# A change to a kernel

A Trainium2 kernel in raw Bass. Each change is traced through the code before it is run; then its result is given, and at the end why.

## The inputs

From the reference program:

~~~python
kernel_name = 'mk_decoder_postln_d2_seqx_r8_7b1a79'
~~~

The reference program's inputs, by name, type and shape:

~~~text
x: float32 [32, 128, 128]
ctx_1024: float32 [32, 77, 128]
fside_Bx16xSxS2_0: float32 [32, 16, 128, 77]
fside_SxS2_0: float32 [128, 77]
mask_BxS2_bf0: bool [32, 77]
L0_attn_wq: float32 [128, 128]
L0_attn_wk: float32 [128, 128]
L0_attn_wv: float32 [128, 128]
L0_attn_wo: float32 [128, 128]
L0_xattn_Wq1: float32 [8, 128, 16]
L0_xattn_Wk1: float32 [8, 128, 16]
L0_xattn_Wv1: float32 [8, 128, 16]
L0_xattn_Wo1: float32 [128, 128]
L0_xattn_Wq2: float32 [8, 128, 16]
L0_xattn_Wk2: float32 [8, 128, 16]
L0_xattn_Wv2: float32 [8, 128, 16]
L0_xattn_Wo2: float32 [128, 128]
L0_xattn_E1: float32 [64, 128]
L0_xattn_D1: float32 [128, 64]
L0_xattn_E2: float32 [64, 128]
L0_xattn_D2: float32 [128, 64]
L0_xattn_g1: float32 [128]
L0_xattn_b1: float32 [128]
L0_xattn_g2: float32 [128]
L0_xattn_b2: float32 [128]
L0_xattn_g3: float32 [128]
L0_xattn_b3: float32 [128]
L0_ffn_router_w: float32 [8, 128]
L0_ffn_router_bias: float32 [8]
L0_ffn_sw1: float32 [128, 256]
L0_ffn_sw3: float32 [128, 256]
L0_ffn_sw2: float32 [256, 128]
L0_ffn_ew1: float32 [8, 128, 128]
L0_ffn_ew2: float32 [8, 128, 128]
L1_attn_ln_w: float32 [128]
L1_attn_ln_b: float32 [128]
L1_attn_W_in: float32 [128, 512]
L1_attn_conv_w: float32 [256, 1, 4]
L1_attn_conv_b: float32 [256]
L1_attn_W_xproj: float32 [256, 40]
L1_attn_W_dt: float32 [8, 256]
L1_attn_b_dt: float32 [256]
L1_attn_A_log: float32 [256, 16]
L1_attn_D_param: float32 [256]
L1_attn_W_out: float32 [256, 128]
L1_xattn_Wq: float32 [128, 128]
L1_xattn_bq: float32 [128]
L1_xattn_Wk: float32 [128, 128]
L1_xattn_bk: float32 [128]
L1_xattn_Wv: float32 [128, 128]
L1_xattn_bv: float32 [128]
L1_xattn_Wo: float32 [128, 128]
L1_xattn_bo: float32 [128]
L1_ffn_gate_W: float32 [8, 128]
L1_ffn_W_gate: float32 [8, 512, 128]
L1_ffn_W_up: float32 [8, 512, 128]
L1_ffn_W_down: float32 [8, 128, 512]
~~~

## The kernel

This version passes the check below. Parts that the changes do not touch are left out, as marked.

~~~python
from contextlib import ExitStack
import concourse.bass as bass
import numpy as np
from concourse import mybir
F32 = mybir.dt.float32
BF16 = mybir.dt.bfloat16
ALU = mybir.AluOpType
ACT = mybir.ActivationFunctionType
AX_X = mybir.AxisListType.X
P = 128
B = 32
D = 128
GB = 4
NG = B // GB
T = GB * P
# ... lines 16 to 22 left out
    def sb(self, name, shape, dt=F32, ctx=None):
        return (ctx or self.ctx).enter_context(self.nc.sbuf_tensor(name, shape, dt))
# ... lines 25 to 41 left out
        ins = nc.vector.bn_stats(ln["st"][:, b, :], src[:, b, :])
    dve.drain()
    for b in range(GB):
        ins = nc.vector.bn_aggr(ln["mv"][:, b, :], ln["st"][:, b, :])
# ... lines 46 to 54 left out
        ins = nc.vector.tensor_scalar(out[:, b, :], src[:, b, :], ln["mv"][:, b, 0:1], ln["rs"][:, b:b + 1],
                                      ALU.subtract, ALU.mult)
# ... lines 57 to 60 left out
        ins = nc.vector.scalar_tensor_tensor(out[:, b, :], src[:, b, :], ln["mv"][:, b, 0:1], ln["rs"][:, b:b + 1].to_broadcast([P, D]),
                                             ALU.subtract, ALU.mult)
    ins.then_inc(done, 1)
LN_SEMS = "st mv lv rs"
def pipeline(eng, slot, shift, n, setup, early, prepare, step, end):
    def body(g, par, left):
        for i in range(shift, n):
            step(g, par, i, left)
            for name, stage in prepare.items():
                if left and slot[name] == i:
                    stage(g + 1, 1 - par)
            for name, stage in early.items():
                if left == 2 and slot[name] == i:
                    stage(g + 2, par)
        for i in range(shift):
            if left:
                step(g + 1, 1 - par, i, left)
            for name, stage in end.items():
                if slot[name] == i:
                    stage(g, par)
    setup()
    for stages, g in ((early, 0), (prepare, 0), (early, 1)):
        for stage in stages.values():
            stage(g, g)
    for i in range(shift):
        step(0, 0, i, 2)
    with eng.Fori(0, NG // 2 - 1) as k:
        body(k * 2, 0, 2)
        body(k * 2 + 1, 1, 2)
    body(NG - 2, 0, 1)
    body(NG - 1, 1, 0)
def attention(c, tag, cross, W, wsem, wcount, xsem=None, loads=None):
    nc, X, PS = c.nc, c.X, c.PS
# ... lines 94 to 99 left out
    s = c.sems(tag, "xs xTp xT kp rot q k bd vp v z s_ready mx ma d e sm rr ex rTp ptp pt o_ready oT yp yr y2 xw cs cTp cT am rc amg " + LN_SEMS)
    ctx = ExitStack()
    sb = lambda n, sh, dt=F32: c.sb(tag + n, sh, dt, ctx)
# ... lines 103 to 120 left out
    if cross:
        bqm = sb("bqm", [D, 4])
        XB = sb("XB", [P, GB, D])
        Cs = sb("Cs", [S2, GB, D])
# ... lines 125 to 129 left out
    AUX, OUT = 7, 6
    def bank(i, rows=P, n=512):
        return PS[0:rows, i, 0:n]
# ... lines 133 to 143 left out
    with nc.Block() as block:
        @block.sync
        def _(sp):
            if loads is not None:
                loads(sp)
            if cross:
                sp.dma_start(Cs[:, :, :], c.dram["ctx"][:, 0:GB, :]).then_inc(s["cs"], 16)
                with sp.Fori(1, NG) as g:
                    sp.wait_ge(s["cTp"], g)
                    sp.dma_start(Cs[:, :, :], c.dram["ctx"][:, bass.ds(g * GB, GB), :]).then_inc(s["cs"], 16)
        @block.gpsimd
        def _(pool):
            def rows(g):
                nc.gpsimd.tensor_copy(Xs[:, :, :], group(c, g)).then_inc(s["xs"], 1)
            def keys(g, par):
                if cross:
                    nc.gpsimd.tensor_tensor(am[:, par], padr[:, bass.ds(g * GB, GB), :], am8[:, :].rearrange("p (o k) -> p o k", o=1).to_broadcast([P, GB, S2]), ALU.add).then_inc(s["amg"], 1)
# ... lines 161 to 165 left out
                for j in range(HG):
                    nc.gpsimd.tensor_tensor(flat(BD[:, par, j]), flat(kT[:, :, :]), W["hmask"][:, j:j + 1].to_broadcast([D, GB * KL]), ALU.mult).then_inc(s["bd"], 1)
# ... lines 168 to 170 left out
            def prelude():
# ... lines 172 to 178 left out
                if cross:
                    nc.gpsimd.tensor_scalar(am8[:, :], W["amask"][:, :], float(np.sqrt(DH)), 0.0, ALU.mult, ALU.add).then_inc(s["am"], 1)
                    nc.gpsimd.tensor_scalar(padr[:, :, :], W["pad"][:, :, :], -BIG, 0.0, ALU.mult, ALU.add).then_inc(s["am"], 1)
                    nc.gpsimd.tensor_tensor(bqm[:, :], W["gmask"][:, :], W["bq"][:, :].to_broadcast([D, 4]), ALU.mult).then_inc(s["am"], 1)
# ... lines 183 to 188 left out
            def body(g, par, left):
# ... lines 190 to 194 left out
                if cross:
                    nc.gpsimd.tensor_tensor(XB[:, :, :], group(c, g), W["bo"][:, :].rearrange("p (o d) -> p o d", o=1).to_broadcast([P, GB, D]), ALU.add).then_inc(s["y2"], 1)
                pool.wait_ge(s["rr"], g + 1)
                nc.gpsimd.tensor_tensor(rx[:, :, :].rearrange("p b (h d) -> p (b h) d", d=DH), rr[:, :].rearrange("p (m o) -> p m o", o=1).to_broadcast([P, GB * H, DH]),
                                        one[:, :].rearrange("p (m o) -> p m o", o=1).to_broadcast([P, GB * H, DH]), ALU.mult).then_inc(s["ex"], 1)
# ... lines 200 to 202 left out
        def _(act):
            def exps(g, u):
                act.wait_ge(s["d"], g * UN + u + 1)
                nc.scalar.activation(E[:, u % 2], DD[:, u % 2], ACT.Exp, scale=SCALE).then_inc(s["e"], 1)
            def x_transposed(g):
                act.wait_ge(s["xTp"], g + 1)
                nc.scalar.copy(xT[:, :], bank(AUX)).then_inc(s["xT"], 1)
            def values(g, par):
                act.wait_ge(s["vp"], g + 1)
                nc.scalar.copy(V[:, par].rearrange("p m (j c) -> p m j c", c=32 + DH)[:, :, :, 0:DH], bank(AUX).rearrange("p (m j d) -> p m j d", j=HG, d=DH)).then_inc(s["v"], 1)
            def context(g):
                act.wait_ge(s["cTp"], g + 1)
                nc.scalar.copy(flat(cT[:, :, :]), bank(AUX, D, GB * S2)).then_inc(s["cT"], 1)
            def keys(g):
                act.wait_ge(s["kp"], g * 2 + 1)
                act.wait_ge(s["bd"], g * HG)
                nc.scalar.activation(flat(kT[:, :, :]), bank(AUX, D, GB * S2), ACT.Identity, bias=W["bk"][:, 0:1]).then_inc(s["k"], 1)
# ... lines 220 to 224 left out
            def first_keys():
                act.wait_ge(s["kp"], 1)
                nc.scalar.activation(flat(kT[:, :, :]), bank(AUX, D, GB * S2), ACT.Identity, bias=W["bk"][:, 0:1]).then_inc(s["k"], 1)
            def slot(g, u, left):
                act.wait_ge(s["ptp"], g * UN + u + 1)
                act.wait_ge(s["o_ready"], g * UN + (u if u else 0))
                nc.scalar.copy(PT[:, u % 2], PS[0:KL, 4:6, :].rearrange("p i (h q) -> p (i h) q", q=P)).then_inc(s["pt"], 1)
# ... lines 232 to 234 left out
            def prelude():
# ... lines 236 to 248 left out
                nc.scalar.copy(PT[:, 0], PS[0:KL, 4:6, :].rearrange("p i (h q) -> p (i h) q", q=P)).then_inc(s["pt"], 1)
                exps(0, 1)
                x_transposed(1)
            def body(g, par, left):
# ... lines 253 to 265 left out
                nc.scalar.copy(rT[:, :], bank(AUX)).then_inc(s["rc"], 1)
# ... lines 267 to 272 left out
        def _(dve):
# ... lines 274 to 298 left out
            def rotate(g, i):
# ... lines 300 to 302 left out
                nc.vector.tensor_tensor(t4(R[:, i, :]), t4(bank(AUX)), f4, ALU.mult).then_inc(s["rot"], 1)
# ... lines 304 to 328 left out
            def body(g, par, left):
# ... lines 330 to 352 left out
                dve.wait_ge(s["yp"], g + 1)
                if cross:
                    dve.wait_ge(s["y2"], g + 1)
                nc.vector.tensor_tensor(flat(Y[:, :, :]), bank(AUX), flat(XB[:, :, :] if cross else group(c, g)), ALU.add).then_inc(s["yr"], 1)
# ... lines 357 to 366 left out
        def _(pe):
# ... lines 368 to 378 left out
            def project(g, i):
                if cross:
                    if i == 0:
                        pe.wait_ge(s["cT"], g + 1)
                        nc.tensor.matmul(bank(AUX, D, GB * S2), W["wk"][:, :], flat(cT[:, :, :]), start=True, stop=True).then_inc(s["kp"], 1)
                    else:
                        pe.wait_ge(s["k"], g + 1)
                        nc.tensor.matmul(bank(AUX), W["wq"][:, :], xT[:, :], start=True, stop=True).then_inc(s["kp"], 1)
                else:
# ... lines 388 to 391 left out
                    nc.tensor.matmul(bank(AUX), W[("wk", "wkp", "wq", "wqp")[i]][:, :], xT[:, :], start=True, stop=True).then_inc(s["kp"], 1)
# ... lines 393 to 446 left out
            def body(g, par, left):
# ... lines 448 to 481 left out
                ins.then_inc(s["yp"], 1)
# ... lines 483 to 490 left out
def linear_attention_block(c, W, wsem, wcount, out):
    nc, X, PS = c.nc, c.X, c.PS
# ... lines 493 to 496 left out
    LANES = 2
    NI = NG // LANES
# ... lines 499 to 503 left out
    class Lane:
        def __init__(self, i):
            sb = lambda n, sh, dt=F32: c.sb(f"x{i}_" + n, sh, dt, ctx)
            self.i = i
            self.s = c.sems(f"x{i}_", "ys cs cTp cT yTp yT q kv vs mx d e sm rc pk pq a bda sTp sT bm tt o y2 n b "
# ... lines 509 to 512 left out
            self.Cs = sb("Cs", [S2, GB, D])
# ... lines 514 to 524 left out
        def bank(self, k, r=P):
            return PS[0:r, 4 * self.i + k, :]
# ... lines 527 to 537 left out
    with nc.Block() as block:
        @block.sync
        def _(sp):
            for L in lanes:
                sp.dma_start(L.Cs[:, :, :], c.dram["ctx"][:, L.i * GB:(L.i + 1) * GB, :]).then_inc(L.s["cs"], 16)
            with sp.Fori(1, NI) as g:
                for L in lanes:
                    sp.wait_ge(L.s["cTp"], g)
                    sp.dma_start(L.Cs[:, :, :], c.dram["ctx"][:, bass.ds((g * LANES + L.i) * GB, GB), :]).then_inc(L.s["cs"], 16)
        @block.gpsimd
        def _(pool):
# ... lines 549 to 554 left out
            def rstd(k):
# ... lines 556 to 558 left out
            def setup():
                for L in lanes:
                    nc.gpsimd.tensor_copy(L.Y[:, :, :], X[:, L.i * GB:(L.i + 1) * GB, :]).then_inc(L.s["ys"], 1)
            def rows(L, g):
                pool.wait_ge(L.s["y2"], g * 4 + 4)
# ... lines 564 to 574 left out
        def _(act):
            def setup():
                act.wait_ge(wsem, wcount)
                act.wait_ge(wp, 2)
                nc.scalar.copy(M[:, :, :], PS[:, 0, 0:2 * D].rearrange("p (i d) -> p i d", i=2)).then_inc(ws, 1)
            def context(L, g):
                act.wait_ge(L.s["cTp"], g + 1)
                nc.scalar.copy(flat(L.cT[:, :, :]), L.bank(2)[:, 0:GB * S2]).then_inc(L.s["cT"], 1)
            def y_transposed(k):
                def stage(L, g):
                    act.wait_ge(L.s["yTp"], g * 3 + k)
                    if k < 3:
                        nc.scalar.copy(L.YT[:, :].rearrange("p (b w a) -> p b w a", b=GB, w=W8), L.bank(3).rearrange("p (b a w) -> p b w a", b=GB, w=W8)).then_inc(L.s["yT"], 1)
                    else:
                        nc.scalar.copy(L.YT[:, :], L.bank(3)).then_inc(L.s["yT"], 1)
                return stage
            def values(k):
                def stage(L, g):
                    act.wait_ge(L.s["kv"], g * 2 + k)
                    nc.scalar.copy(flat(L.V[0:KL[k], :, :]), L.bank(2, KL[k])).then_inc(L.s["vs"], 1)
                return stage
            def exps(k, i):
                def stage(L, g):
                    n = P if i == 0 else KL[k]
                    act.wait_ge(L.s["d"], g * 4 + (2 * k + i - 1))
                    nc.scalar.activation(flat(L.E[0:n, i]), flat(L.DD[0:n, i]), ACT.Exp, scale=DH ** -0.25).then_inc(L.s["e"], 1)
                return stage
            def softmax_transposed(k):
                def stage(L, g):
                    act.wait_ge(L.s["sTp"], g * 2 + k)
                    nc.scalar.copy(L.sT[:, :], L.bank(3)).then_inc(L.s["sT"], 1)
# ... lines 606 to 612 left out
        def _(dve):
# ... lines 614 to 646 left out
            def residual(k, done, bk):
                def stage(L, g):
                    dve.wait_ge(L.s[done], g * (1 if k == 3 else 2) + (1 if k == 3 else k))
                    nc.vector.tensor_tensor(flat(L.Y2[:, :, :]), L.bank(bk), flat(L.Y[:, :, :]), ALU.add).then_inc(L.s["y2"], 1)
                    dve.wait_ge(L.s["y2"], g * 4 + k)
# ... lines 652 to 665 left out
            def outer_sum(L, g):
                dve.wait_ge(L.s["b"], g * 3 + 3)
                nc.vector.tensor_tensor(L.Y2[:, :, :], L.Y[:, :, :], group(c, g * LANES + L.i), ALU.add).then_inc(L.s["y2"], 1)
                dve.wait_ge(L.s["y2"], g * 4 + 4)
# ... lines 670 to 673 left out
            run(dve, lambda: dve.wait_ge(wsem, wcount), attend(1) + attend(2) + [residual(3, "d2", 3), post_norm(3), outer_sum, outer_norm])
        @block.tensor
        def _(pe):
# ... lines 677 to 743 left out
            def setup():
# ... lines 745 to 779 left out
def routed_ffn(c, W, wsem, wcount, out):
    nc, X, PS = c.nc, c.X, c.PS
    NE, SC = 8, 2
    SH = 2
    SLOT = {"stats": 0, "rstd": 0, "norm": 1, "gate": 2, "other": 2, "product": 2, "activate": 3, "route1": 3, "route2": 5, "route3": 6, "route4": 6,
            "shared": 6, "start": 7, "x_T": 5, "x_copy": 7, "rows": 6}
    s = c.sems("f_", "xs xTp xT lg h1 h3 ex sg h t y0 acc0 ep ge ey acc x " + LN_SEMS)
    ctx = ExitStack()
    sb = lambda n, sh, dt=F32: c.sb("f_" + n, sh, dt, ctx)
# ... lines 789 to 794 left out
    sel = sb("sel", [P, GB, NE])
# ... lines 796 to 803 left out
    bank = lambda i, r=P: PS[0:r, i, :]
    bc = lambda ap: ap.rearrange("p (n o) -> p n o", o=1).to_broadcast([P, GB, NE])
    SR = TOP2 + 14
    def first(g, e):
        return isinstance(g, int) and g == 0 and e < 2
    with nc.Block() as block:
        @block.gpsimd
        def _(pool):
# ... lines 812 to 815 left out
            def rstd(g, par):
# ... lines 817 to 819 left out
        def _(act):
            def x_copy(g, par):
                act.wait_ge(s["xTp"], g + 1)
                nc.scalar.copy(xT[:, par, :], bank(0)).then_inc(s["xT"], 1)
            def activate(g, par):
                act.wait_ge(s["lg"], g + 1)
                nc.scalar.activation(el[:, :, :].rearrange("p b e -> p (b e)"), PS[:, 1, 0:GB * NE], ACT.Exp, scale=-1.0).then_inc(s["ex"], 1)
# ... lines 827 to 833 left out
            pipeline(act, SLOT, SH, NE, lambda: act.wait_ge(wsem, wcount), {"x_copy": x_copy}, {"activate": activate}, step, {})
        @block.vector
        def _(dve):
# ... lines 837 to 883 left out
            def norm(g, par):
                ln_apply(dve, nc, group(c, g), Acc[:, par], ln, s, g + 1, s["x"])
            pipeline(dve, SLOT, SH, NE, lambda: dve.wait_ge(wsem, wcount), {},
# ... lines 887 to 889 left out
        def _(pe):
            def transpose(g, par):
                pe.wait_ge(s["xs"], g + 1)
                if not isinstance(g, int) or g > 0:
                    pe.wait_ge(s["h"], g)
                for b in range(GB):
                    ins = nc.tensor.transpose(PS[:, 0, b * P:(b + 1) * P], Xs[:, b, :], c.identf[:, :])
                ins.then_inc(s["xTp"], 1)
# ... lines 898 to 918 left out
            def hidden(g, par, e):
                if not first(g, e):
                    pe.wait_ge(s["ge"], g * NE + e - 1)
                nc.tensor.matmul(bank(6 + e % 2), W["ew1"][:, e, :], xT[:, par, :], start=True, stop=True).then_inc(s["ep"], 1)
            def step(g, par, e, left):
                if isinstance(g, int) and g == 0 and e == 0:
# ... lines 925 to 927 left out
                if not first(g, e):
# ... lines 929 to 934 left out
                elif left:
                    hidden(g + 1, 1 - par, e + 2 - NE)
            pipeline(pe, SLOT, SH, NE, lambda: pe.wait_ge(wsem, wcount), {"x_T": transpose}, {"gate": gate, "other": other, "shared": shared}, step, {})
    c.end_phase(ctx)
PHASES[3] = routed_ffn
def state_space(c, W, wsem, wcount, out):
    nc, X, PS = c.nc, c.X, c.PS
    CH, NS, DC = 2, 16, 4
    NI = NS * CH
# ... lines 944 to 950 stand in the diff
    Xn = sb("Xn", [P, GB, D])
    xnT = sb("xnT", [D, GB, DC - 1 + P])
    Wc = sb("Wc", [D, DC, CH * P])
    U2 = sb("U2", [P, 2, CH, T])
    SZ = sb("SZ", [P, 2, CH, T])
    DT = sb("DT", [P, 2, CH, T])
    DU = sb("DU", [P, 2, CH, T])
    hi = sb("hi", [96, 2, T], BF16)
    E1 = sb("E1", [P, CH, T])
# ... lines 960 to 966 stand in the diff
    dA = sb("dA", [P, ND, GB, P])
    hst = sb("h", [P, ND, T])
    Cs = sb("Cs", [P, ND, T])
    hC = sb("hC", [P, ND, T])
    ln, iln = c.ln, {k: (c.sb("m_i" + k, v.shape, F32, ctx) if k not in ("half", "eps") else v) for k, v in c.ln.items()}
    bank = lambda i, r=P: PS[0:r, i, :]
    bl = lambda ap: ap.rearrange("p (b l) -> p b l", b=GB)
# ... lines 974 to 980 stand in the diff
        @block.sync
        def _(sp):
            sp.dma_start(Wc[:, :, :], c.dram["w4_cwr"]).then_inc(s["cw"], 16)
        @block.gpsimd
        def _(pool):
            def setup():
                nc.gpsimd.memset(nm[:, 2, :], -1.0)
                nc.gpsimd.memset(xnT[:, :, 0:DC - 1], 0.0).then_inc(s["xp0"], 1)
                nc.gpsimd.memset(dA[:, :, :, 0:1], 0.0).then_inc(s["z0"], 1)
# ... lines 990 to 992 left out
                nc.gpsimd.tensor_tensor(Wc[:, :, :], Wc[:, :, :], W["win"][:, 0:CH * P].rearrange("p (o e) -> p o e", o=1).to_broadcast([D, DC, CH * P]), ALU.mult).then_inc(s["wc"], 1)
            def inner_norm(g, par):
                ln_rstd(pool, nc, iln, si, g + 1)
                pool.wait_ge(si["rs"], g + 1)
                if not isinstance(g, int) or g > 0:
# ... lines 998 to 1001 left out
            def inputs(g, par):
                pool.wait_ge(s["dt"], g + 1)
                nc.gpsimd.tensor_tensor(DU[:, par], DT[:, par], U2[:, par], ALU.mult).then_inc(s["du"], 1)
            def step(g, par, i, left):
                n = i // CH
                pool.wait_ge(s["h"], g * NI + i + 1)
                pool.wait_ge(s["Cs"], g * NS + n + 1)
                if not first(g, i, ND):
                    pool.wait_ge(s["yacc"], g * NI + i - ND + 1)
                nc.gpsimd.tensor_tensor(hC[:, i % ND, :], hst[:, i % ND, :], Cs[:, n % ND, :], ALU.mult).then_inc(s["hC"], 1)
            def norm(g, par):
# ... lines 1013 to 1015 left out
        def _(act):
            def setup():
# ... lines 1018 to 1022 left out
                nc.scalar.activation(A[:, :, :], A[:, :, :], ACT.Copy, scale=-1.0).then_inc(s["A"], 1)
                act.wait_ge(s["A"], 2)
            def inner_norm(g, par):
                act.wait_ge(s["nm"], g * 2 + 2)
                for b in range(GB):
                    ins = nc.scalar.activation(Xn[:, b, :], X[:, bass.ds(g * GB + b, 1), :].rearrange("p o d -> p (o d)"), ACT.Identity, scale=iln["rs"][:, b:b + 1], bias=nm[:, 1, b:b + 1])
                ins.then_inc(s["n"], 1)
            def normalised(g, par):
                act.wait_ge(s["xnp"], g + 1)
                nc.scalar.activation(xnT[:, :, DC - 1:DC - 1 + P], bl(bank(0)), ACT.Identity, scale=W["lnw"][:, 0:1], bias=W["lnb"][:, 0:1]).then_inc(s["xnT"], 1)
            def z_copied(g, par):
                for ch in range(CH):
                    act.wait_ge(s["z"], g * CH + ch + 1)
                    nc.scalar.copy(SZ[:, par, ch, :], bank(AUX[ch])).then_inc(s["zc"], 1)
            def silus(g, par):
                for ch in range(CH):
                    act.wait_ge(s["xpc"], g * CH + ch + 1)
                    nc.scalar.activation(U2[:, par, ch, :], bank(AUX[ch]), ACT.Silu, bias=W["cb"][:, ch:ch + 1]).then_inc(s["u"], 1)
                act.wait_ge(s["zc"], g * CH + CH)
# ... lines 1042 to 1051 stand in the diff
                    nc.scalar.activation(DT[:, par, ch, :], bank(AUX[ch]), ACT.Identity, bias=W["bdt"][:, ch:ch + 1]).then_inc(s["ab"], 1)
                act.wait_ge(s["ab"], g * 3 + 2)
                nc.scalar.activation(L[:, :, :], DT[:, par], ACT.Abs).then_inc(s["ab"], 1)
                act.wait_ge(s["ab"], g * 3 + 3)
                nc.scalar.activation(E1[:, :, :], L[:, :, :], ACT.Exp, scale=-1.0).then_inc(s["e"], 1)
            def logs(g, par):
                act.wait_ge(s["w"], g + 1)
                nc.scalar.activation(L[:, :, :], E2[:, :, :], ACT.Ln).then_inc(s["l"], 1)
            def step(g, par, i, left):
# ... lines 1061 to 1075 stand in the diff
                dve.wait_ge(wsem, wcount)
                dve.wait_ge(s["xp0"], 1)
                dve.wait_ge(s["z0"], 1)
            def stats(g, par):
                ln_stats(dve, nc, group(c, g), iln, si, g + 1)
            def rest(g, par):
                dve.wait_ge(s["hi"], g + 1)
                nc.vector.tensor_tensor(R[:, :], bank(0, 96), hi[:, par, :], ALU.subtract).then_inc(s["r"], 1)
            def middle(g, par):
                dve.wait_ge(s["r"], g * 2 + 1)
                nc.vector.tensor_copy(hi[32:64, par, :], R[32:64, :]).then_inc(s["sp"], 1)
                nc.vector.tensor_copy(hi[64:96, par, :], R[64:96, :]).then_inc(s["sp"], 1)
            def last(g, par):
                dve.wait_ge(s["sp"], g * 3 + 2)
                nc.vector.tensor_tensor(R[64:96, :], R[64:96, :], hi[64:96, par, :], ALU.subtract).then_inc(s["r"], 1)
                dve.wait_ge(s["r"], g * 2 + 2)
                nc.vector.tensor_copy(hi[64:96, par, :], R[64:96, :]).then_inc(s["sp"], 1)
            def one_more(g, par):
                dve.wait_ge(s["e"], g + 1)
                nc.vector.tensor_scalar(E2[:, :, :], E1[:, :, :], 1.0, None, ALU.add).then_inc(s["w"], 1)
            def rounding(g, par):
                dve.wait_ge(s["w"], g + 1)
                nc.vector.scalar_tensor_tensor(E1[:, :, :], E2[:, :, :], -1.0, E1[:, :, :], ALU.add, ALU.subtract).then_inc(s["t"], 1)
            def softplus(g, par):
                dve.wait_ge(s["l"], g + 1)
                nc.vector.scalar_tensor_tensor(DT[:, par], DT[:, par], 0.0, L[:, :, :], ALU.max, ALU.add).then_inc(s["m"], 1)
                dve.wait_ge(s["m"], g + 1)
                dve.wait_ge(s["t"], g + 1)
                nc.vector.tensor_tensor(DT[:, par], DT[:, par], E1[:, :, :], ALU.subtract).then_inc(s["dt"], 1)
            def step(g, par, i, left):
                n, ch = i // CH, i % CH
# ... lines 1107 to 1118 stand in the diff
                nc.vector.tensor_tensor_scan(hst[:, i % ND, :], dA[:, i % ND].rearrange("p b l -> p (b l)"), bank(u), 0.0, ALU.mult, ALU.add).then_inc(s["h"], 1)
            def gated(g, par):
                dve.wait_ge(s["yacc"], g * NI + NI)
                for ch in range(CH):
                    nc.vector.scalar_tensor_tensor(YG[:, ch, :], U2[:, par, ch, :], W["dp"][:, ch:ch + 1], bank(5 + ch), ALU.mult, ALU.add).then_inc(s["y1"], 1)
                dve.wait_ge(s["y1"], g * 2 + 2)
                nc.vector.tensor_tensor(YG[:, :, :], YG[:, :, :], SZ[:, par], ALU.mult).then_inc(s["y2"], 1)
            def residual(g, par):
                dve.wait_ge(s["yp"], g + 1)
                nc.vector.scalar_tensor_tensor(flat(Xn[:, :, :]), flat(group(c, g)), 2.0, bank(7), ALU.mult, ALU.add).then_inc(s["r2"], 1)
                dve.wait_ge(s["r2"], g + 1)
                ln_stats(dve, nc, Xn, ln, s, g + 1)
            def norm(g, par):
                ln_apply(dve, nc, group(c, g), Xn, ln, s, g + 1, s["x"])
            pipeline(dve, SLOT, SH, NI, setup, {"inner_stats": stats},
                     {"rest": rest, "middle": middle, "last": last, "one_more": one_more, "rounding": rounding, "softplus": softplus}, step,
                     {"gated": gated, "residual": residual, "norm": norm})
        @block.tensor
        def _(pe):
            def setup():
                pe.wait_ge(wsem, wcount)
                pe.wait_ge(s["wc"], 1)
            def transposed(g, par):
                pe.wait_ge(s["n"], g + 1)
                if not isinstance(g, int) or g > 0:
                    pe.wait_ge(s["ab"], g * 3)
                for b in range(GB):
                    ins = nc.tensor.transpose(PS[:, 0, b * P:(b + 1) * P], Xn[:, b, :], c.identf[:, :])
                ins.then_inc(s["xnp"], 1)
            def project_z(g, par):
                pe.wait_ge(s["xnT"], g + 1)
                for ch in range(CH):
                    nc.tensor.matmul(bank(AUX[ch]), W["win"][:, (CH + ch) * P:(CH + ch + 1) * P], xnT[:, :, DC - 1:DC - 1 + P], start=True, stop=True).then_inc(s["z"], 1)
            def project_x(g, par):
                for ch in range(CH):
                    pe.wait_ge(s["zc"], g * CH + ch + 1)
                    for k in range(DC):
                        ins = nc.tensor.matmul(bank(AUX[ch]), Wc[:, k, ch * P:(ch + 1) * P], xnT[:, :, k:k + P], start=(k == 0), stop=(k == DC - 1))
                    ins.then_inc(s["xpc"], 1)
# ... lines 1158 to 1201 stand in the diff
                nc.tensor.matmul(bank(5 + ch), c.identf[:, :], hC[:, i % ND, :], start=(n == 0), stop=(n == NS - 1)).then_inc(s["yacc"], 1)
            def output(g, par):
                pe.wait_ge(s["y2"], g + 1)
                for b in range(GB):
# ... lines 1206 to 1212 stand in the diff
def context_attention(c, W, wsem, wcount, out):
    attention(c, "k_", True, W, wsem, wcount)
PHASES[5] = context_attention
def sinkhorn_ffn(c, W, wsem, wcount, out):
    nc, X, PS = c.nc, c.X, c.PS
    NE, F, ITERS, SK_EPS = 8, 512, 20, 0.05
    FC = F // P
    K2 = 2 * B
    NT = (2 * B * P + NE * (P - 1)) // P
# ... lines 1222 to 1228 left out
    sb = lambda n, sh, dt=F32: c.sb("e_" + n, sh, dt, ctx)
# ... lines 1230 to 1236 left out
    XL = sb("XL", [P, 2, T])
    LA = sb("LA", [P, B, NE])
    E = sb("E", [P, B, NE])
# ... lines 1240 to 1244 left out
        W[n] = sb("w_" + n, sh, dt)
# ... lines 1246 to 1269 left out
    bank = lambda i, r=P: PS[0:r, i, :]
# ... lines 1271 to 1277 left out
    with nc.Block() as block:
        @block.sync
        def _(sp):
            for k in (0, 1):
                sp.dma_start(XD[P * (RB + k * B):P * (RB + k * B + B), :].rearrange("(b p) d -> p b d", p=P), X[:, :, :]).then_inc(s["xd"], 16)
# ... lines 1283 to 1324 left out
        def _(act):
            act.wait_ge(wsem, wcount)
            for g in range(NG):
# ... lines 1328 to 1330 left out
                nc.scalar.copy(XL[:, g % 2], bank(TRP[g % 2])).then_inc(s["xL"], 1)
# ... lines 1332 to 1345 left out
            def gated(i):
# ... lines 1347 to 1350 left out
            def turned(i):
                act.wait_ge(s["hT"], i + 1)
                if i >= 2:
                    act.wait_ge(s["y"], i - 1)
                nc.scalar.copy(HT[:, i % 2, :], bank(HTB[i % 2])).then_inc(s["hTc"], 1)
# ... lines 1356 to 1361 left out
        def _(dve):
# ... lines 1363 to 1367 left out
            for k in range(ITERS):
# ... lines 1369 to 1383 left out
                nc.vector.tensor_scalar(dg[:, :], c.identf[0:NE, 0:NE], gm[:, 0:1], None, ALU.mult).then_inc(s["dg"], 1)
# ... lines 1385 to 1392 left out
            nc.vector.tensor_scalar(LA[:, :, :], E[:, :, :], float(np.finfo(np.float32).tiny), None, ALU.is_ge).then_inc(s["w"], 1)
# ... lines 1394 to 1476 left out
        def _(pe):
# ... lines 1478 to 1494 left out
            for k in range(ITERS):
# ... lines 1496 to 1498 left out
                nc.tensor.transpose(PS[0:NE, SINK, 0:P], cm[:, :], c.identf[:, :]).then_inc(s["cT"], 1)
# ... lines 1500 to 1507 left out
            nc.tensor.matmul(PS[:, TOTAL, 0:B * NE], W["onesb"][:, :], counts, start=True, stop=True).then_inc(s["rk"], 1)
# ... lines 1509 to 1516 left out
            def x_transposed(i):
# ... lines 1518 to 1520 left out
                nc.tensor.transpose(PS[:, XTB, 0:P], XG[:, i % RB, :], c.identf[:, :]).then_inc(s["xT"], 1)
# ... lines 1522 to 1528 left out
            def h_transposed(i):
# ... lines 1530 to 1532 left out
                for f in range(FC):
                    ins = nc.tensor.transpose(PS[:, HTB[i % 2], f * P:(f + 1) * P], H[:, i % 2, f * P:(f + 1) * P], c.identf[:, :])
# ... lines 1535 to 1553 left out
    c.end_phase(ctx)
PHASES[6] = sinkhorn_ffn
def plan_weights():
    return {
        1: {"wq": [D, D], "wqp": [D, D], "wk": [D, D], "wkp": [D, D], "wv": [D, D], "wo": [D, D],
            "cos": [D, P], "sin": [D, P], "hmask": [D, 4], "cmask": ([P, P], BF16)},
        2: {"wq1": [D, D], "wkv1": [D, 2, D], "wo1": [D, 2, 2, D], "wq2": [D, D], "wkv2": [D, 2, D], "wo2": [D, 2, 2, D],
# ... lines 1561 to 1567 stand in the diff
        6: {"gw": [D, 8], "idx": [P, 8], "ones": [P, P]},
    }
def late_weights():
    return {"onesb": ([P, P], BF16), "tri": ([P, P], BF16), "iota": ([P, P], F32), "row": ([P, 1], F32), "spare": ([P, 71], F32), "again": ([P, 256], F32),
            "wg": ([D, 8, 512], F32), "wu": ([D, 8, 512], F32), "wd": ([P, 32, D], F32)}
def program(nc, dram, out):
    ctx = ExitStack()
    with ctx:
        c = Core(nc, ctx, dram)
        c.X = c.sb("X", [P, B, D])
        c.identf = c.sb("identf", [P, P])
# ... lines 1579 to 1581 left out
        c.PS = ctx.enter_context(nc.psum_tensor("PS", [P, 8, 512], F32))
        rows = P * (2 * B + 4)
# ... lines 1584 to 1586 left out
        for ph, ws in plan.items():
            Ws[ph] = {}
            for n, sh in ws.items():
                sh, dt = sh if isinstance(sh, tuple) else (sh, F32)
# ... lines 1591 to 1600 left out
        def later_loads(sp):
            sp.dma_start(c.X[:, GB:B, :], dram["x"][:, GB:B, :]).then_inc(s_rest, 16)
            for ph in list(plan)[1:]:
                load(sp, ph)
        with nc.Block() as block:
            @block.sync
            def _(sp):
                sp.dma_start(c.X[:, 0:GB, :], dram["x"][:, 0:GB, :]).then_inc(s_x, 16)
                sp.dma_start(c.identf[:, :], dram["identf"]).then_inc(sem[1], 16)
# ... lines 1610 to 1626 left out
def layout(a):
# ... lines 1628 to 1641 left out
    w["w1_sin"] = (np.sin(ang)[:, i].T * np.where(np.arange(D) % 2, 1, -1)[:, None]).astype(f)
    w["w1_hmask"] = (np.arange(D)[:, None] % 32 // 8 == np.arange(4)[None, :]).astype(f)
    w["w5_gmask"] = (np.arange(D)[:, None] // 32 == np.arange(4)[None, :]).astype(f)
    w["w1_cmask"] = np.where(np.arange(P)[None, :] > np.arange(P)[:, None], -BIG, 0.0).astype(bf)
    order = np.array([4 * (i % 2) + i // 2 for i in range(8)])
    head = lambda m: m[order].transpose(1, 0, 2).reshape(D, D)
    for k in (1, 2):
        w[f"w2_wq{k}"] = head(a[f"L0_xattn_Wq{k}"])
        w[f"w2_wkv{k}"] = np.stack([head(a[f"L0_xattn_Wk{k}"]), head(a[f"L0_xattn_Wv{k}"])], 1)
        wo = a[f"L0_xattn_Wo{k}"].T.reshape(4, 2, 16, D)
        z = np.zeros((4, 2, 16, 2, 2, D), f)
# ... lines 1653 to 1657 left out
    w["w2_d1"], w["w2_d2"] = a["L0_xattn_D1"].T, a["L0_xattn_D2"].T
    w["w2_bdm"] = (np.arange(D)[:, None] // 16 == np.arange(D)[None, :] // 16).astype(f)
    tok = np.arange(P) % 16 * 8 + np.arange(P) // 16
    w["w2_qmask"] = np.where(np.arange(D)[None, :] % 16 > tok[:, None], -BIG, 0.0).astype(bf)
    for n in ("g1", "b1", "g2", "b2", "g3", "b3"):
        w["w2_" + n] = np.tile(a["L0_xattn_" + n], (P, 1))
    w["w3_rw"] = a["L0_ffn_router_w"].T
    w["w3_rb"] = np.tile(a["L0_ffn_router_bias"], (P, 1))
    w["w3_idx"] = np.tile(np.arange(8, 0, -1, dtype=f), (P, 1))
    w["w3_sw1"], w["w3_sw3"] = a["L0_ffn_sw1"], a["L0_ffn_sw3"]
    w["w3_sw2"] = a["L0_ffn_sw2"].reshape(2, P, D).transpose(1, 0, 2)
# ... lines 1669 to 1680 stand in the diff
    w["w5_bq"], w["w5_bk"] = a["L1_xattn_bq"][:, None], a["L1_xattn_bk"][:, None]
    w["w5_bv"], w["w5_bo"] = np.tile(a["L1_xattn_bv"], (P, 1)), np.tile(a["L1_xattn_bo"], (P, 1))
    w["w5_hmask"], w["w5_amask"] = w["w1_hmask"], a["fside_SxS2_0"]
    w["w5_pad"] = np.broadcast_to(a["mask_BxS2_bf0"][None], (P, B, S2))
    w["w6_gw"], w["w6_idx"], w["w6_ones"] = a["L1_ffn_gate_W"].T, w["w3_idx"], np.ones((P, P), f)
    w["w6_wg"], w["w6_wu"] = (a["L1_ffn_W_" + n].transpose(2, 0, 1) for n in ("gate", "up"))
    w["w6_wd"] = a["L1_ffn_W_down"].transpose(2, 0, 1).reshape(4, P, 8, D).transpose(1, 2, 0, 3).reshape(P, 32, D)
    w["w6_onesb"], w["w6_tri"] = np.ones((P, P)).astype(bf), (np.arange(P)[:, None] < np.arange(P)[None, :]).astype(bf)
    w["w6_iota"], w["w6_row"] = np.tile(np.arange(P, dtype=f), (P, 1)), np.arange(P, dtype=f)[:, None]
    w["w6_spare"] = w["w6_row"] + P * (np.arange(71, dtype=f) % 4)[None, :]
    w["w6_again"] = np.tile((np.arange(256) % B != 0).astype(f), (P, 1))
    return w
def kernel(**inputs):
    import concourse.bacc as _bacc
    from concourse.bass_utils import run_bass_kernel_spmd as _run
    a = {k: np.asarray(v) for k, v in inputs.items()}
    lay = layout(a)
    need = ["x", "ctx", "identf", "identb"] + [f"w{ph}_{n}" for ph, ws in plan_weights().items() for n in ws] + ["w4_cwr"] + [f"w6_{n}" for n in late_weights()]
    nc = _bacc.Bacc("TRN2", target_bir_lowering=False, num_devices=1)
    arrays, dram = {}, {}
    for name in need:
        v = np.ascontiguousarray(lay[name])
        arrays[f"in_{name}"] = v
        dram[name] = nc.dram_tensor(f"in_{name}", v.shape, mybir.dt.from_np(v.dtype), kind="ExternalInput").ap()
    out = nc.dram_tensor("out_0_dram", (B, P, D), F32, kind="ExternalOutput").ap()
# ... lines 1706 to 1708 left out
~~~

## The check

Each version is built for the chip and then run in the instruction-level simulator with its race detector on. The run must end, and the outputs must be finite and agree with the reference within bounds. A version can fail by a data race, a semaphore race, a deadlock, NaN or inf, wrong values, a read of memory that it has not written, or a refusal by the build. The simulator fills memory that was never written with NaN and refuses most reads of bytes that still belong to an earlier tile.

## Change 1, to the kernel above

~~~diff
--- before.py
+++ after.py
@@ -944,7 +944,7 @@
     ND = 4
     SH = 8
     s = c.sems("m_", "A cw wc xp0 z0 nm n xnp xnT xpc z zc sz u dtp dtr bcp hi r sp dv ab e w l t m dt du "
-                     "B C dA dBu h Cs hC yacc y1 y2 yp r2 x " + LN_SEMS + " ist imv ilv irs")
+                     "B C BTp BT Dg dTp dT dA dB0 dBu h Cs hC yacc y1 y2 yp r2 x " + LN_SEMS + " ist imv ilv irs")
     si = {k: s["i" + k] for k in LN_SEMS.split()}
     ctx = ExitStack()
     sb = lambda n, sh, dt=F32: c.sb("m_" + n, sh, dt, ctx)
@@ -960,7 +960,10 @@
     E2 = sb("E2", [P, CH, T])
     L = sb("L", [P, CH, T])
     YG = sb("YG", [P, CH, T])
-    dtr = sb("dtr", [8, T])
+    dtr = sb("dtr", [104, T])
+    BT = sb("BT", [P, 2, GB, NS])
+    Dg = sb("Dg", [P, ND, GB, P])
+    DuT = sb("DuT", [P, 2, GB, P])
     R = sb("R", [96, T])
     A = sb("A", [P, CH, NS])
     nm = sb("nm", [P, 3, GB])
@@ -974,7 +977,7 @@
     AUX = (7, 0)
     SLOT = {"gated": 3, "output": 0, "residual": 5, "rstd": 4, "norm": 7, "project_z": 8, "z_copy": 14, "project_x": 10, "silus": 17, "dt_b_c": 15,
             "parts": 21, "rest": 19, "middle": 20, "last": 20, "dt": 18, "dt_bias": 24, "one_more": 23, "logs": 26,
-            "rounding": 23, "softplus": 25, "inputs": 26, "inner_stats": 11, "inner_rstd": 12, "inner_norm": 18, "xn_T": 23, "xn_copy": 28}
+            "rounding": 23, "softplus": 25, "inputs": 26, "inner_stats": 11, "inner_rstd": 12, "inner_norm": 18, "xn_T": 23, "xn_copy": 28, "du_T": 27, "du_copy": 31}
     def first(g, i, depth):
         return isinstance(g, int) and g == 0 and i < depth
     with nc.Block() as block:
@@ -1042,10 +1045,22 @@
                 nc.scalar.activation(SZ[:, par], SZ[:, par], ACT.Silu).then_inc(s["sz"], 1)
                 nc.scalar.preload_act_table_set("natural_log_exp_and_others")
             def parts(g, par):
-                act.wait_ge(s["dtp"], g + 1)
-                nc.scalar.copy(dtr[:, :], bank(7, 8)).then_inc(s["dtr"], 1)
                 act.wait_ge(s["bcp"], g + 1)
+                nc.scalar.copy(dtr[96:104, :], PS[96:104, 0, :]).then_inc(s["dtr"], 1)
                 nc.scalar.copy(hi[:, par, :], bank(0, 96)).then_inc(s["hi"], 1)
+                act.wait_ge(s["BTp"], g + 1)
+                nc.scalar.copy(BT[:, par].rearrange("p b n -> p (b n)"), PS[:, 7, 0:GB * NS]).then_inc(s["BT"], 1)
+            def turned(g, par):
+                act.wait_ge(s["dTp"], g + 1)
+                nc.scalar.copy(DuT[:, par].rearrange("p b d -> p (b d)"), bank(7)).then_inc(s["dT"], 1)
+            def diagonals(g, par, n):
+                if n == 0:
+                    act.wait_ge(s["BT"], g + 1)
+                if not first(g, n, ND):
+                    act.wait_ge(s["dB0"], g * NS + n - ND + 1)
+                for b in range(GB):
+                    ins = nc.scalar.activation(Dg[:, n % ND, b, :], c.identf[:, :], ACT.Copy, scale=BT[:, par, b, n:n + 1])
+                ins.then_inc(s["Dg"], 1)
             def step_sizes(g, par):
                 for ch in range(CH):
                     act.wait_ge(s["dv"], g * CH + ch + 1)
@@ -1061,15 +1076,23 @@
                 n, ch = i // CH, i % CH
                 if i == 0:
                     act.wait_ge(s["dt"], g + 1)
+                if isinstance(g, int) and g == 0 and i == 0:
+                    diagonals(0, 0, 0)
+                    diagonals(0, 0, 1)
                 if not first(g, i, ND):
                     act.wait_ge(s["h"], g * NI + i - ND + 1)
                 nc.scalar.activation(dA[:, i % ND, :, 1:P], bl(DT[:, par, ch, :])[:, :, 1:P], ACT.Exp, scale=A[:, ch, n:n + 1]).then_inc(s["dA"], 1)
+                if ch == 0:
+                    if n + 2 < NS:
+                        diagonals(g, par, n + 2)
+                    elif left:
+                        diagonals(g + 1, 1 - par, n + 2 - NS)
                 if ch == 1:
                     act.wait_ge(s["C"], g * NS + n + 1)
                     if not first(g, n, ND):
                         act.wait_ge(s["hC"], g * NI + CH * (n - ND + 1))
                     nc.scalar.copy(Cs[:, n % ND, :], bank(3)).then_inc(s["Cs"], 1)
-            pipeline(act, SLOT, SH, NI, setup, {"inner_norm": inner_norm, "xn_copy": normalised}, {"z_copy": z_copied, "silus": silus, "parts": parts, "dt_bias": step_sizes, "logs": logs}, step, {})
+            pipeline(act, SLOT, SH, NI, setup, {"inner_norm": inner_norm, "xn_copy": normalised}, {"z_copy": z_copied, "silus": silus, "parts": parts, "dt_bias": step_sizes, "logs": logs, "du_copy": turned}, step, {})
         @block.vector
         def _(dve):
             def setup():
@@ -1107,12 +1130,13 @@
                 if i == 0:
                     dve.wait_ge(s["du"], g + 1)
                 if ch == 0:
+                    dve.wait_ge(s["dB0"], g * NS + n + 1)
+                    u = 2 + n % 2 * 2
+                else:
                     dve.wait_ge(s["B"], g * NS + n + 1)
-                    if not first(g, n, 1):
-                        dve.wait_ge(s["h"], g * NI + i - 1)
-                u = 4 if ch == 0 else 1 + n % 2
-                nc.vector.tensor_tensor(bank(u), bank(1 + n % 2), DU[:, par, ch, :], ALU.mult).then_inc(s["dBu"], 1)
-                dve.wait_ge(s["dBu"], g * NI + i + 1)
+                    u = 1
+                    nc.vector.tensor_tensor(bank(u), bank(u), DU[:, par, ch, :], ALU.mult).then_inc(s["dBu"], 1)
+                    dve.wait_ge(s["dBu"], g * NS + n + 1)
                 dve.wait_ge(s["dA"], g * NI + i + 1)
                 if not first(g, i, ND):
                     dve.wait_ge(s["hC"], g * NI + i - ND + 1)
@@ -1158,44 +1182,65 @@
             def dt_b_c(g, par):
                 pe.wait_ge(s["u"], g * CH + CH)
                 for ch in range(CH):
-                    ins = nc.tensor.matmul(bank(7, 8), W["wxd"][:, ch, :], U2[:, par, ch, :], start=(ch == 0), stop=(ch == CH - 1))
-                ins.then_inc(s["dtp"], 1)
-                for ch in range(CH):
-                    ins = nc.tensor.matmul(bank(0, 96), W["wxb"][:, ch, :], U2[:, par, ch, :], start=(ch == 0), stop=(ch == CH - 1))
+                    ins = nc.tensor.matmul(bank(0, 104), W["wxb"][:, ch, :], U2[:, par, ch, :], start=(ch == 0), stop=(ch == CH - 1))
                 ins.then_inc(s["bcp"], 1)
+                for b in range(GB):
+                    for ch in range(CH):
+                        ins = nc.tensor.matmul(PS[:, 7, b * NS:(b + 1) * NS], U2[:, par, ch, b * P:(b + 1) * P], W["wxb"][:, ch, 0:NS], start=(ch == 0), stop=(ch == CH - 1))
+                ins.then_inc(s["BTp"], 1)
+            def du_transposed(g, par):
+                pe.wait_ge(s["du"], g + 1)
+                for b in range(GB):
+                    ins = nc.tensor.transpose(PS[:, 7, b * P:(b + 1) * P], DU[:, par, 0, b * P:(b + 1) * P], c.identf[:, :])
+                ins.then_inc(s["dTp"], 1)
             def step_sizes(g, par):
                 pe.wait_ge(s["dtr"], g + 1)
                 for ch in range(CH):
                     if ch == 1:
                         pe.wait_ge(s["r"], g * 2 + 1)
-                    nc.tensor.matmul(bank(AUX[ch]), W["wdt"][:, ch * P:(ch + 1) * P], dtr[:, :], start=True, stop=True).then_inc(s["dv"], 1)
+                    if ch == 0:
+                        pe.wait_ge(s["BT"], g + 1)
+                    nc.tensor.matmul(bank(AUX[ch]), W["wdt"][96:104, ch * P:(ch + 1) * P], dtr[96:104, :], start=True, stop=True).then_inc(s["dv"], 1)
             def spread_b(g, par, n):
                 if n == 0:
                     pe.wait_ge(s["sp"], g * 3 + 3)
-                if not first(g, n, 2):
-                    pe.wait_ge(s["h"], g * NI + CH * (n - 1))
-                nc.tensor.matmul(bank(1 + n % 2), W["sel"][:, n:n + 1].to_broadcast([96, P]), hi[:, par, :], start=True, stop=True).then_inc(s["B"], 1)
+                if not first(g, n, 1):
+                    pe.wait_ge(s["h"], g * NI + CH * n)
+                nc.tensor.matmul(bank(1), W["sel"][:, n:n + 1].to_broadcast([96, P]), hi[:, par, :], start=True, stop=True).then_inc(s["B"], 1)
             def spread_c(g, par, n):
                 if n == 0:
                     pe.wait_ge(s["sp"], g * 3 + 3)
                 if not first(g, n, 1):
                     pe.wait_ge(s["Cs"], g * NS + n)
                 nc.tensor.matmul(bank(3), W["sel"][:, NS + n:NS + n + 1].to_broadcast([96, P]), hi[:, par, :], start=True, stop=True).then_inc(s["C"], 1)
+            def first_half_input(g, par, n):
+                if n == 0:
+                    pe.wait_ge(s["dT"], g + 1)
+                pe.wait_ge(s["Dg"], g * NS + n + 1)
+                if not first(g, n, 2):
+                    pe.wait_ge(s["h"], g * NI + CH * (n - 2) + 1)
+                for b in range(GB):
+                    ins = nc.tensor.matmul(PS[:, 2 + n % 2 * 2, b * P:(b + 1) * P], DuT[:, par, b, :], Dg[:, n % ND, b, :], start=True, stop=True)
+                ins.then_inc(s["dB0"], 1)
             def step(g, par, i, left):
                 n, ch = i // CH, i % CH
                 if isinstance(g, int) and g == 0 and i == 0:
+                    first_half_input(0, 0, 0)
+                    first_half_input(0, 0, 1)
                     spread_b(0, 0, 0)
                     spread_c(0, 0, 0)
-                    spread_b(0, 0, 1)
                 if ch == 0:
+                    if n + 2 < NS:
+                        first_half_input(g, par, n + 2)
+                    elif left:
+                        first_half_input(g + 1, 1 - par, n + 2 - NS)
+                else:
                     if n + 1 < NS:
+                        spread_b(g, par, n + 1)
                         spread_c(g, par, n + 1)
                     elif left:
+                        spread_b(g + 1, 1 - par, 0)
                         spread_c(g + 1, 1 - par, 0)
-                elif n + 2 < NS:
-                    spread_b(g, par, n + 2)
-                elif left:
-                    spread_b(g + 1, 1 - par, n + 2 - NS)
                 if n == 0 and not (isinstance(g, int) and g == 0):
                     pe.wait_ge(s["y1"], g * 2 - 1 + ch)
                 pe.wait_ge(s["hC"], g * NI + i + 1)
@@ -1206,7 +1251,7 @@
                     for ch in range(CH):
                         ins = nc.tensor.matmul(PS[:, 7, b * D:(b + 1) * D], YG[:, ch, b * P:(b + 1) * P], W["wout"][:, ch, :], start=(ch == 0), stop=(ch == CH - 1))
                 ins.then_inc(s["yp"], 1)
-            pipeline(pe, SLOT, SH, NI, setup, {"xn_T": transposed}, {"project_z": project_z, "project_x": project_x, "dt_b_c": dt_b_c, "dt": step_sizes}, step,
+            pipeline(pe, SLOT, SH, NI, setup, {"xn_T": transposed}, {"project_z": project_z, "project_x": project_x, "dt_b_c": dt_b_c, "dt": step_sizes, "du_T": du_transposed}, step,
                      {"output": output})
     c.end_phase(ctx)
 PHASES[4] = state_space
@@ -1561,7 +1606,7 @@
             "e1": [64, D], "d1": [64, D], "e2": [64, D], "d2": [64, D], "bdm": [D, D], "qmask": ([P, D], BF16),
             "g1": [P, D], "b1": [P, D], "g2": [P, D], "b2": [P, D], "g3": [P, D], "b3": [P, D]},
         3: {"rw": [D, 8], "rb": [P, 8], "idx": [P, 8], "sw1": [D, 256], "sw3": [D, 256], "sw2": [P, 2, D], "ew1": [D, 8, P], "ew2": [P, 8, D]},
-        4: {"lnw": [D, 1], "lnb": [D, 1], "win": [D, 512], "cb": [P, 2], "wxd": [P, 2, 8], "wxb": [P, 2, 96], "wdt": [8, 256],
+        4: {"lnw": [D, 1], "lnb": [D, 1], "win": [D, 512], "cb": [P, 2], "wxb": [P, 2, 104], "wdt": [104, 256],
             "bdt": [P, 2], "alog": [P, 2, 16], "dp": [P, 2], "wout": [P, 2, D], "sel": ([96, 32], BF16)},
         5: {"wq": [D, D], "wk": [D, D], "wv": [D, D], "wo": [D, D], "bq": [D, 1], "bk": [D, 1], "bv": [P, D], "bo": [P, D],
             "hmask": [D, 4], "gmask": [D, 4], "amask": [P, S2], "pad": ([P, B, S2], mybir.dt.uint8)},
@@ -1669,12 +1714,13 @@
     w["w3_ew1"], w["w3_ew2"] = a["L0_ffn_ew1"].transpose(1, 0, 2), a["L0_ffn_ew2"].transpose(1, 0, 2)
     ch = lambda m: m.reshape(2, P, -1).transpose(1, 0, 2)
     w["w4_lnw"], w["w4_lnb"] = a["L1_attn_ln_w"][:, None], a["L1_attn_ln_b"][:, None]
-    w["w4_win"], w["w4_wdt"] = a["L1_attn_W_in"], a["L1_attn_W_dt"]
+    w["w4_win"] = a["L1_attn_W_in"]
+    w["w4_wdt"] = np.concatenate([np.zeros((96, 256), f), a["L1_attn_W_dt"]], 0)
     w["w4_cwr"] = np.tile(a["L1_attn_conv_w"][:, 0, :].T[None], (D, 1, 1))
     w["w4_cb"], w["w4_bdt"], w["w4_dp"] = (ch(a["L1_attn_" + n])[:, :, 0] for n in ("conv_b", "b_dt", "D_param"))
     w["w4_alog"], w["w4_wout"] = ch(a["L1_attn_A_log"]), ch(a["L1_attn_W_out"])
     wx = ch(a["L1_attn_W_xproj"])
-    w["w4_wxd"], w["w4_wxb"] = wx[:, :, 0:8], np.tile(wx[:, :, 8:40], (1, 1, 3))
+    w["w4_wxb"] = np.concatenate([np.tile(wx[:, :, 8:40], (1, 1, 3)), wx[:, :, 0:8]], 2)
     w["w4_sel"] = (np.arange(96)[:, None] % 32 == np.arange(32)[None, :]).astype(bf)
     for n in ("q", "k", "v", "o"):
         w["w5_w" + n] = a["L1_xattn_W" + n].T
~~~

### Trace

1. Hunks in order.
   - Semaphore names BTp, BT, Dg, dTp, dT, dB0 are added.
   - Buffers: dtr grows to [104, T]; BT, Dg (ND slots) and DuT (2 slots) are new.
   - SLOT gains du_T 27 and du_copy 31.
   - ACT `parts` copies rows 96:104 of bank 0, then hi, then BT from bank 7. `turned`, `diagonals` and calls in `step` are new.
   - DVE `step`: ch 0 scans bank 2 or 4 directly; ch 1 multiplies in place in bank 1; dBu now counts once per n.
   - PE: one 104-row product, BT products into bank 7, `du_transposed`, `first_half_input` into banks 2/4, spread_b always into bank 1, and a reordered `step`.
   - Weights: wxd merged into wxb [P,2,104]; wdt padded to [104,256].

2. Space and operands. Dg is 4*4*128*4 = 8192 bytes per partition, DuT 4096, BT 512: 12.5 KiB added. dtr stays 2048 bytes per partition. wxb is 832 bytes against 64 + 768 before. The printed buffers of this phase come to roughly 123 KiB with X, so no total near 208 KiB can be formed from the printed lines. The 104-row output starts at partition 0. The `wdt[96:104]` and `dtr[96:104]` operands both start at 96, a legal tile row in the Trainium skill's tensor-engine page, with K = 8 inside one strip. ACT reads and writes start at 96. The `ACT.Copy` scale is a [P,1] SBUF operand, which that engine takes. No refusal is seen here.

3. Is dtr or BT read before it is written? `step_sizes` on PE waits `s["dtr"]` g+1, and `diagonals` with n == 0 waits `s["BT"]` g+1. wdt rows 96 to 103 hold W_dt by the concatenate in `layout`; rows 96:104 of wxb's product are its last eight columns, wx[:, :, 0:8]. Both reads are fed.

4. Bank 0 and bank 7 reuse. dt_b_c waits u at g*CH+CH, so both silus reads are done. BT goes into bank 7 while ACT reads bank 0. `step_sizes` ch 0 rewrites bank 7 after `pe.wait_ge(s["BT"], g + 1)`; ch 1 rewrites bank 0 after r, which follows hi, itself behind dtr on ACT. `du_transposed` writes bank 7 after du, which follows dt, l, w, e and ab, so the ab readers are finished. These close.

5. Banks 1, 2, 4 and Dg slots. spread_b n waits h = g*32 + 2n, so the scan of ch 1 for n-1 is done. first_half_input n waits h = g*32 + 2(n-2) + 1, the scan of step 2(n-2), which last read the same bank. diagonals n waits dB0 = g*16 + n - 3, the product that last read that Dg slot. The counts agree with one dB0 and one h increment per unit.

6. First trips.
   - PE step 0 runs first_half_input 0 and 1, waiting dT 1 and Dg 1, 2. ACT runs `turned(0)` in the prelude and diagonals 0 and 1 at its step 0.
   - PE then does spread_b and spread_c 0, then first_half_input 2, waiting Dg 3 and h 1. ACT step 0 gives Dg 3 after dA. DVE step 0 needs dB0 1 and dA 1, and gives h 1.
   - PE waits hC 1; pool needs Cs 1, from ACT step 1, which needs C 1. That is already issued.
   - PE step 1 issues spread_b 1 (h 2) and spread_c 1 (Cs 1). DVE step 1 needs B 1, present. ACT step 3 needs C 2, from PE step 1.
   The start runs.

7. Middle trip, i = 8 (n = 4). PE first_half_input 6 needs Dg 7, issued by ACT step 8 (diagonals 6, needing dB0 3), and h 9. DVE step 8 needs dB0 5, from PE step 4, and dA 9, from ACT step 8. No cycle here.

8. Preparation of group 1 up to slot 27. ACT logs at 26 is behind ACT step 26, which needs h 23. DVE softplus at 25 waits l; DVE already has h 26 by then. dt follows, then pool inputs at 26, then du 2. PE `du_transposed(1)` at 27 gets du 2 and writes bank 7, giving dTp 2. This also runs.

9. Who supplies dT before the next group's first first_half_input? PE step i = 28 has n = 14, ch = 0. Since n + 2 = 16 is not below NS, `first_half_input(g + 1, 1 - par, n + 2 - NS)` is called with n = 0. Its first line is `pe.wait_ge(s["dT"], g + 1)`, where g is already the next group: in body 0 the wait is dT >= 2.
   - dT is raised only in `turned`, once per group. The prelude gives 1. The second comes from `turned(1)`, at SLOT "du_copy": 31.
   - `pipeline` runs `step(g, par, i, left)` before the stages of slot i, so ACT reaches `turned(1)` only after its own step 31.

10. Can ACT pass its step 31 while PE stands at step 28? ACT step 31 has n = 15, ch = 1, and executes `act.wait_ge(s["C"], g * NS + n + 1)`: C >= 16 in body 0.
   - spread_c 0 comes from PE step 0; spread_c n+1 is issued in the else branch, at ch = 1. By the end of PE step 27 (n = 13), spread_c 14 has been issued, so C is 15.
   - spread_c 15 is issued at PE step 29 (n = 14, ch = 1).
   - PE step 29 lies behind the dT wait of step 28. No other instruction raises C.
   ACT steps 28 to 30 do not help: step 29 needs C 15, which is met, and step 30 waits h >= 27. ACT therefore stops at step 31, before `turned(1)`.

11. Can anything reorder this? Each engine has its own instruction stream, and a wait holds the instructions behind it. The Trainium skill's tensor-engine page lets PE pull only weight loads ahead of matmuls, which does not let spread_c 15's C increment pass a wait. The cycle is PE step 28 -> dT 2 -> ACT step 31 -> C 16 -> PE step 29. It needs no particular timing.
   The old PE code issued spread_c n+1 at ch = 0, so 15 came at step 28, but the new call order puts the dT wait at that point.

12. Remaining places. The output stage at slot 0 of the next group rewrites bank 7; PE has by then waited on dT in first_half_input, so the copy out is ordered. The DVE dBu wait of g*NS+n+1 matches one increment per n. DU and DuT are split by par. No race is found before step 28 of the first body.

13. Weighing. The wait cycle is met in group 0 on every schedule: PE halts on dT >= 2, ACT on C >= 16, and DVE and pool then starve. Lesser doubts are an unseen space total and a builder rule on the partition-96 operands, neither supported by the printed lines. The forecast is a hang.

Verdict before the run: it deadlocks (chance of passing: 3 in 100).

### Result

The version deadlocked.

~~~text
DeadlockException: Deadlock detected!
simulate(): machine quiescent with 22 timeline(s) still parked — deadlock:
  Core 0: PE waits for ACT, ACT waits for PE.
  The program has branches, so an instruction said to be still to come may never run.
  Core 0: PE is stuck at I-7786 (Matmult, kernel.py:1180): m_zc (Sem120) is 2 and must be >= 3. ACT I-5339 (TensorCopy, kernel.py:1039) would add 1, but comes 9 instructions after I-5321, where ACT is stuck; 5 more instructions would add to it.
  Core 0: ACT is stuck at I-5321 (EventSemaphore, just before kernel.py:1094): m_C (Sem139) is 6 and must be >= 7. PE I-7764 (Matmult, kernel.py:1215) adds 1 on each pass of its loop, and PE is stuck in that loop at I-7786; 58 more instructions would add to it.
  Core 0: SP is stuck at I-8989 (EventSemaphore, just after kernel.py:986): barrier_Pool_Activation_PE_DVE_SP_release (Sem97) is 0 and must be >= 1. PL I-8992 (EventSemaphore, just before kernel.py:33) would add 4, but comes 352 instruct
~~~

## Trying a fix

PE stands in `project_x(1)`, slot 10, on `m_zc` 3. ACT adds that in `z_copied(1)`, slot 14, but stops in step 13 on `m_C` 7. `spread_c` 6 gives the 7; the change moved it from PE step 10 to step 11, behind the stopped stage. The SP line is cut and concerns only a barrier. The same lateness closes slot 18 (dtr 2 against C 11) and trace step 10's cycle. `spread_b` has the same slip: at a group's step 0 PE waits for y1 from `gated`, slot 3, while DVE step 3 needs B of n = 1, issued only at PE step 1. The repair must issue both spreads at ch 0, before `first_half_input`: at step 28, C 16 must precede the dT wait. The stage slots stay.

~~~diff
--- before.py
+++ after.py
@@ -1231,15 +1231,14 @@
                     spread_c(0, 0, 0)
                 if ch == 0:
+                    if n + 1 < NS:
+                        spread_c(g, par, n + 1)
+                        spread_b(g, par, n + 1)
+                    elif left:
+                        spread_c(g + 1, 1 - par, 0)
+                        spread_b(g + 1, 1 - par, 0)
                     if n + 2 < NS:
                         first_half_input(g, par, n + 2)
                     elif left:
                         first_half_input(g + 1, 1 - par, n + 2 - NS)
-                else:
-                    if n + 1 < NS:
-                        spread_b(g, par, n + 1)
-                        spread_c(g, par, n + 1)
-                    elif left:
-                        spread_b(g + 1, 1 - par, 0)
-                        spread_c(g + 1, 1 - par, 0)
                 if n == 0 and not (isinstance(g, int) and g == 0):
                     pe.wait_ge(s["y1"], g * 2 - 1 + ch)
~~~

C 7 is now issued at PE step 10, C 11 at 18 and C 16 at 28 before the dT wait, so ACT reaches slots 14, 21 and 31. The new risk is `spread_b` at ch 0 waiting for h 2n+2. DVE step 2n+1 needs only B n+1, dA 2n+2 and hC 2n-2, none from behind that wait. At group boundaries B of n = 1 precedes the y1 wait. Bank guards and counts stay. Values have yet to be checked; a pass is likely. Chance of passing: 88 in 100.

The patched version passed the check.

The pass confirms the new call order as a whole; `spread_b`'s move was not run alone, nor was the patched version run on a chip. It cures the fault; PE now waits for h 2n+2 a step earlier.

The words "must issue both spreads at ch 0, before `first_half_input`" are too strong. By the code, `"project_x": 12` would also open slot 10, though not slot 18 or step 28, and at ch 0 `spread_b` may follow `first_half_input`. The second was not run.

"needs only B n+1": step 2n+1 also follows step 2n's waits and earlier stages.

## Why change 1 failed

Each engine runs its stream in order, and a wait holds every increment behind it, as the code and the message show. Before the change, `spread_c(g, par, n + 1)` at ch 0 protected `project_x` and `dt`: PE raised the count that ACT needed before it blocked.

The Trainium skill's architecture page gives each engine its own instruction stream, with only semaphores between them, so a chip would hang too.

The trace in hindsight. The outcome was reached by a different cycle; the reported one was missed. Steps 9 and 10 decided it. Their dT/C cycle holds in the code but lies later and was not reached.

- Step 8, "This also runs": false. PE stops at slot 10 and would block again at slot 18.
- Step 13, "PE halts on dT >= 2, ACT on C >= 16": the first halt is `zc` >= 3 and `C` >= 7.

The patched version lacks the dT cycle: `spread_c` precedes `first_half_input` at step 28. The failing version reached the simulator, so the build did not refuse it, which settles step 13's space and operand doubts.

To carry over. When a change moves an increment to a later step of a software pipeline, recheck every place, in a stage or in a step, where the producing engine blocks on the consumer: to reach its answer, the consumer may need from the producing engine, directly or through another engine, only increments issued before that block.
